# A change to a kernel

A Trainium2 kernel in Tile for eight cores. Each change is traced through the code before it is run; then its result is given, and at the end why.

## The inputs

From the reference program:

~~~python
kernel_name = 'mk_conv_preact_d1_conv_nchw256_8b64b0'
def setup_float32(seed: int = 0):
    np.random.seed(seed)
    _w = jnp.asarray
    def _rec_inputs():
        import jax
        import jax.numpy as jnp
        _gk = jax.random.key(0)
        x = 7.22e-05 + 1 * jax.random.normal(jax.random.fold_in(_gk, 1), (32, 256, 32, 32), jnp.float32)
        return x
    x = _rec_inputs()
    def _L0_conv_setup():
        import jax, jax.numpy as jnp
        import numpy as np
        N_HEADS = 8
        EMBED_C = 256
        OUT_C = 256
        MASK_CENTER = True
        def _to_multihead(t):
            B, C, S = t.shape
            return jnp.transpose(t.reshape(B, N_HEADS, C // N_HEADS, S), (0, 1, 3, 2))
        key = jax.random.key(0)
        ks = jax.random.split(key, 5)
        B, C, H, W = (32, 256, 32, 32)
        x = jax.random.normal(ks[0], (B, C, H, W), dtype=jnp.float32)
        s = 1.0 / np.sqrt(C)
        q_w = jax.random.normal(ks[1], (EMBED_C, C), dtype=jnp.float32) * s
        q_b = jax.random.normal(ks[2], (EMBED_C,), dtype=jnp.float32) * s
        kv_w = jax.random.normal(ks[3], (EMBED_C + OUT_C, C), dtype=jnp.float32) * s
        kv_b = jax.random.normal(ks[4], (EMBED_C + OUT_C,), dtype=jnp.float32) * s
        return {'x': x, 'q_w': q_w, 'q_b': q_b, 'kv_w': kv_w, 'kv_b': kv_b}
    _L0_conv_all = _L0_conv_setup()
    _L0_conv_in = {k: v for k, v in _L0_conv_all.items() if k in ('q_w', 'q_b', 'kv_w', 'kv_b', )}
    del _L0_conv_all
    return {
        "x": x,
        "L0_conv_q_w": _L0_conv_in["q_w"],
        "L0_conv_q_b": _L0_conv_in["q_b"],
        "L0_conv_kv_w": _L0_conv_in["kv_w"],
        "L0_conv_kv_b": _L0_conv_in["kv_b"],
    }
def setup_inputs():
    return {k: jnp.asarray(v).astype(jnp.bfloat16) for k, v in setup_float32(0).items()}
~~~

## The kernel

This version passes the check below.

~~~python
import concourse.bass as bass
import concourse.tile as tile
from concourse import mybir
BF = mybir.dt.bfloat16
F32 = mybir.dt.float32
ALU = mybir.AluOpType
ACTF = mybir.ActivationFunctionType
def input_shard_spec():
    return {"x": (("core_a", "core_b", "hbm"), None, None, None)}
def kernel(tc, ins, outs):
    nc = tc.nc
    x = ins["x"]
    out = outs[0]
    NI = x.shape[0]
    S = 1024
    CH = 256
    NC = S // CH
    xv = x[:, :, :, :].rearrange("b (t p) h w -> b p t (h w)", p=128)
    ov = out[:, :, :, :].rearrange("(r b) (t p) h w -> b t p r (h w)", b=NI, p=128)
    scale = 1.0 / float(32.0) ** 0.5
    from contextlib import ExitStack
    with ExitStack() as es:
        cpool = es.enter_context(tc.sbuf_pool(name="const", bufs=1))
        rpool = es.enter_context(tc.sbuf_pool(name="recv", bufs=1))
        xpool = es.enter_context(tc.sbuf_pool(name="x", bufs=1))
        qkv = es.enter_context(tc.sbuf_pool(name="qkv", bufs=2))
        ppool = es.enter_context(tc.sbuf_pool(name="p", bufs=6))
        wk = es.enter_context(tc.sbuf_pool(name="wk", bufs=2))
        sps = es.enter_context(tc.psum_pool(name="sps", bufs=3))
        ops = es.enter_context(tc.psum_pool(name="ops", bufs=2))
        recv = [[rpool.tile([128, 8, S], BF, name=f"rv{b}_{t}") for t in range(2)] for b in range(NI)]
        cc = es.enter_context(
            tc.collective(
                replica_groups=[list(range(8))],
                shared_outs=[recv[b][t][:] for b in range(NI) for t in range(2)],
                sems=2 * NI,
            )
        )
        xt = []
        for b in range(NI):
            xt.append(xpool.tile([128, 2, S], BF, name=f"x{b}"))
        nc.sync.dma_start(out=xt[0][:], in_=xv[0])
        wq = ppool.tile([128, 2, 256], BF, name="wq", tag="pt")
        nc.sync.dma_start(out=wq[:], in_=ins["L0_conv_q_w"][:, :].rearrange("(t p) c -> p t c", p=128))
        wkv = ppool.tile([128, 4, 256], BF, name="wkv", tag="pt")
        nc.sync.dma_start(out=wkv[:], in_=ins["L0_conv_kv_w"][:, :].rearrange("(t p) c -> p t c", p=128))
        bqk = cpool.tile([128, 4], BF, name="bqk")
        nc.sync.dma_start(out=bqk[:, 0:2], in_=ins["L0_conv_q_b"][:].rearrange("(t p) -> p t", p=128))
        nc.sync.dma_start(out=bqk[:, 2:4], in_=ins["L0_conv_kv_b"][0:256].rearrange("(t p) -> p t", p=128))
        bv1 = cpool.tile([1, 256], BF, name="bv1")
        nc.sync.dma_start(out=bv1[:], in_=ins["L0_conv_kv_b"][256:512].rearrange("(o c) -> o c", o=1))
        for b in range(1, NI):
            nc.sync.dma_start(out=xt[b][:], in_=xv[b])
        ones = cpool.tile([128, 128], BF, name="ones")
        nc.vector.memset(ones[:], 1.0)
        ident = cpool.tile([128, 128], BF, name="ident")
        nc.gpsimd.affine_select(out=ident[:], in_=ones[:, :128], pattern=[[-1, 128]], compare_op=ALU.is_equal,
                                fill=0.0, base=0, channel_multiplier=1)
        gtmp = cpool.tile([128, 128], F32, name="gtmp")
        nc.vector.memset(gtmp[:], 0.125)
        gmat = cpool.tile([128, 128], F32, name="gmat")
        nc.gpsimd.affine_select(out=gmat[:], in_=gtmp[:], pattern=[[-8, 16], [0, 8]], compare_op=ALU.is_ge,
                                fill=0.0, base=0, channel_multiplier=1)
        nc.gpsimd.affine_select(out=gmat[:], in_=gmat[:], pattern=[[8, 16], [0, 8]], compare_op=ALU.is_ge,
                                fill=0.0, base=7, channel_multiplier=-1)
        dsel = cpool.tile([128, NC, 32], BF, name="dsel")
        nc.vector.memset(dsel[:], 0.0)
        for c in range(NC):
            nc.vector.memset(dsel[:, c, c : c + 1], 1.0)
        rsel = cpool.tile([128, NC, 4, 32], BF, name="rsel")
        for c in range(NC):
            nc.gpsimd.affine_select(out=rsel[:, c], in_=ones[:, :128].rearrange("p (a b) -> p a b", a=4),
                                    pattern=[[-32, 4], [0, 32]], compare_op=ALU.is_equal,
                                    fill=0.0, base=-c, channel_multiplier=1)
        dinit = cpool.tile([128, CH], F32, name="dinit")
        nc.vector.memset(dinit[:], 1.0)
        for c in range(NC):
            lo = 1 if c == 0 else 0
            nc.gpsimd.affine_select(out=dinit[:, lo:],
                                    in_=dinit[:, lo:], pattern=[[0, CH - lo]], compare_op=ALU.not_equal,
                                    fill=0.0, base=-c, channel_multiplier=1)
            for h in range(1, 4):
                nc.gpsimd.affine_select(out=dinit[:, lo:], in_=dinit[:, lo:], pattern=[[0, CH - lo]],
                                        compare_op=ALU.not_equal, fill=0.0, base=-(c + 32 * h), channel_multiplier=1)
        neghalf = cpool.tile([128, 2], F32, name="neghalf")
        nc.vector.memset(neghalf[:], -0.5)
        wT = cpool.tile([128, 2, 768], BF, name="wT")
        for ct in range(2):
            tp = sps.tile([128, 768], BF, name="tp", tag="S")
            for o in range(6):
                src = wq[:, o, ct * 128 : ct * 128 + 128] if o < 2 else wkv[:, o - 2, ct * 128 : ct * 128 + 128]
                nc.tensor.transpose(tp[:, o * 128 : o * 128 + 128], src, ident[:])
            nc.vector.tensor_copy(wT[:, ct, :], tp[:])
        bvb = cpool.tile([128, 2, 256], BF, name="bvb")
        bp = sps.tile([128, 256], F32, name="bp", tag="S")
        nc.tensor.matmul(bp[:], lhsT=ones[0:1, 0:128], rhs=bv1[:], start=True, stop=True)
        for j in range(2):
            nc.vector.tensor_copy(bvb[:, j, :], bp[:])
        st_img = {}
        def prologue(b):
            D = {}
            def norm():
                stats = wk.tile([128, 2, 2, 6], F32, name="stats")
                mv = wk.tile([128, 2, 2], F32, name="mv")
                for t in range(2):
                    for k in range(2):
                        nc.vector.bn_stats(stats[:, t, k, :], xt[b][:, t, k * 512 : k * 512 + 512])
                    nc.vector.bn_aggr(mv[:, t, :], stats[:, t, :, :])
                sq = wk.tile([128, 2], F32, name="sq")
                nc.vector.tensor_tensor(sq[:], mv[:, :, 0], mv[:, :, 0], ALU.mult)
                nc.vector.scalar_tensor_tensor(mv[:, :, 1], mv[:, :, 1], 1e-5, sq[:], ALU.add, ALU.add)
                gp = sps.tile([128, 2, 2], F32, name="gp", tag="S")
                nc.tensor.matmul(gp[:], lhsT=gmat[:], rhs=mv[:], start=True, stop=True)
                gs = wk.tile([128, 2, 2], F32, name="gs")
                nc.vector.tensor_copy(gs[:], gp[:])
                sq2 = wk.tile([128, 2], F32, name="sq2")
                nc.vector.tensor_tensor(sq2[:], gs[:, :, 0], gs[:, :, 0], ALU.mult)
                var = wk.tile([128, 2], F32, name="var")
                nc.vector.tensor_tensor(var[:], gs[:, :, 1], sq2[:], ALU.subtract)
                nc.vector.tensor_scalar(var[:], var[:], 1e-5, None, ALU.max)
                rstd = wk.tile([128, 2], F32, name="rstd")
                nc.gpsimd.tensor_tensor(rstd[:], var[:], neghalf[:], ALU.pow)
                nmr = wk.tile([128, 2], F32, name="nmr")
                nc.vector.scalar_tensor_tensor(nmr[:], gs[:, :, 0], -1.0, rstd[:], ALU.mult, ALU.mult)
                xn = qkv.tile([128, 2, S], BF, name="xn", bufs=1)
                for t in range(2):
                    nc.vector.tensor_scalar(xn[:, t, :], xt[b][:, t, :], rstd[:, t : t + 1], nmr[:, t : t + 1],
                                            ALU.mult, ALU.add)
                D["xn"] = xn
                D["q"] = [qkv.tile([128, S], BF, name=f"q{t}") for t in range(2)]
                D["k"] = [qkv.tile([128, S], BF, name=f"k{t}") for t in range(2)]
                D["v"] = qkv.tile([128, 8, 256], BF, name="v")
            def qk(t, which):
                def f():
                    dst = D["q" if which == 0 else "k"][t]
                    pp = sps.tile([128, 2, 512], F32, name="pp", tag="S")
                    o = which * 256 + t * 128
                    for n in range(2):
                        for ct in range(2):
                            nc.tensor.matmul(pp[:, n, :], lhsT=wT[:, ct, o : o + 128],
                                             rhs=D["xn"][:, ct, n * 512 : n * 512 + 512],
                                             start=(ct == 0), stop=(ct == 1))
                    nc.vector.tensor_scalar(dst[:].rearrange("p (n f) -> p n f", n=2), pp[:],
                                            bqk[:, which * 2 + t : which * 2 + t + 1], None, ALU.add)
                return f
            def vv(m):
                def f():
                    pv = sps.tile([128, 2, 2, 256], F32, name="pv", tag="S")
                    for n in range(4):
                        kb = m * 4 + n
                        for ct in range(2):
                            nc.tensor.matmul(pv[:, n // 2, n % 2, :], lhsT=D["xn"][:, ct, kb * 128 : kb * 128 + 128],
                                             rhs=wT[:, ct, 512:768], start=(ct == 0), stop=(ct == 1))
                    for n in range(2):
                        nc.vector.tensor_tensor(D["v"][:, m * 4 + 2 * n : m * 4 + 2 * n + 2, :], pv[:, n], bvb[:], ALU.add)
                return f
            st_img[b] = D
            return [norm, qk(0, 1), qk(0, 0), vv(0), vv(1), qk(1, 1), qk(1, 0)]
        def emit_S(b, t, c, j):
            D = st_img[b]
            Q, K = D["q"][t], D["k"][t]
            diag = j == c
            w = 384 if diag else 512
            pts = []
            for g in range(2):
                sp = sps.tile([128, 2, 512], F32, name="sp", tag="S")
                for i in range(2):
                    for u in range(2):
                        h = 2 * g + u
                        kb = 2 * j + i
                        r = slice(32 * h, 32 * h + 32)
                        if diag and i == 1:
                            nc.tensor.matmul(sp[:, u, 256:384], lhsT=K[r, kb * 128 : kb * 128 + 128],
                                             rhs=Q[r, c * CH + 128 : c * CH + 256], start=True, stop=True)
                        else:
                            nc.tensor.matmul(sp[:, u, i * 256 : i * 256 + 256], lhsT=K[r, kb * 128 : kb * 128 + 128],
                                             rhs=Q[r, c * CH : c * CH + 256], start=True, stop=True)
                pt = ppool.tile([128, 2, 512], BF, name="pt")
                nc.scalar.activation(pt[:, :, :w], sp[:, :, :w], ACTF.Exp, scale=scale)
                if diag:
                    for i in range(2):
                        v = pt[:, :, i * 256 : i * 256 + 128]
                        nc.gpsimd.affine_select(out=v, in_=v, pattern=[[0, 2], [1, 128]], compare_op=ALU.is_ge,
                                                fill=0.0, base=-1, channel_multiplier=-1)
                pts.append(pt)
            return pts
        cur = {}
        def emit_PV(b, t, c, j, pts, first, last):
            D = st_img[b]
            V = D["v"]
            if first:
                cur["od"] = ops.tile([128, 2, CH], F32, name="od")
            od = cur["od"]
            diag = j == c
            for kind in range(2):
                for i in range(2):
                    for h in range(4):
                        kb = 2 * j + i
                        pt = pts[h // 2]
                        r = slice(32 * h, 32 * h + 32)
                        lhsT = V[:, kb, 128 * t + 32 * h : 128 * t + 32 * h + 32] if kind == 0 else dsel[:, c, :]
                        half = diag and i == 1
                        rhs = pt[:, h % 2, 256:384] if half else pt[:, h % 2, i * 256 : i * 256 + 256]
                        o = od[r, kind, 128:256] if half else od[r, kind, :]
                        nc.tensor.matmul(o, lhsT=lhsT, rhs=rhs, start=(first and kind == 0 and i == 0),
                                         stop=(last and kind == 1 and i == 1), skip_group_check=True,
                                         tile_position=(0, 32 * h))
            if last:
                if c == 0:
                    D["o", t] = wk.tile([128, NC, CH], BF, name="osb")
                    D["d", t] = wk.tile([128, CH], F32, name="dsb")
                osb, dsb = D["o", t], D["d", t]
                nc.vector.tensor_copy(osb[:, c, :], od[:, 0, :])
                nc.vector.tensor_tensor(dsb[:], od[:, 1, :], dinit[:] if c == 0 else dsb[:], ALU.add)
                if c == NC - 1:
                    rec = wk.tile([128, CH], F32, name="rec")
                    nc.vector.reciprocal(rec[:], dsb[:])
                    recb = wk.tile([128, CH], BF, name="recb")
                    nc.vector.tensor_copy(recb[:], rec[:])
                    rp = sps.tile([128, NC, CH], F32, name="rp", tag="S")
                    for cc_ in range(NC):
                        nc.tensor.matmul(rp[:, cc_, :], lhsT=rsel[:, cc_].rearrange("p a b -> p (a b)"), rhs=recb[:],
                                         start=True, stop=True)
                    at = osb
                    nc.vector.tensor_tensor(at[:], osb[:], rp[:], ALU.mult)
                    ot = wk.tile([128, S], BF, name="ot")
                    nc.gpsimd.tensor_tensor(ot[:], at[:].rearrange("p c f -> p (c f)"), xt[b][:, t, :], ALU.add)
                    inc = cc.remote_dma_broadcast_einops(recv[b][t][:], ot[:], remote_sem=cc.sems[2 * b + t],
                                                         repeat="R p f -> S p R f")
                    cc.wait_inc(cc.sems[2 * b + t], inc, acquire=[recv[b][t][:]])
                    nc.sync.dma_start(out=ov[b, t], in_=recv[b][t][:])
        for f in prologue(0):
            f()
        steps = []
        for b in range(NI):
            for t in range(2):
                for c in range(NC):
                    order = [c] + list(range(c))
                    for n, j in enumerate(order):
                        steps.append((b, t, c, j, n == 0, n == c))
        LAG = 2
        pend = []
        fill = []
        for n, (b, t, c, j, first, last) in enumerate(steps):
            m = n % 20
            if m == 0 and b + 1 < NI:
                fill = prologue(b + 1)
            pts = emit_S(b, t, c, j)
            pend.append((b, t, c, j, pts, first, last))
            if len(pend) > LAG:
                emit_PV(*pend.pop(0))
            if fill and m >= 2 and m % 2 == 0:
                fill.pop(0)()
        for p in pend:
            emit_PV(*p)
~~~

## The check

Each version is built for the chip and then run in the instruction-level simulator with its race detector on. The run must end, and the outputs must be finite and agree with the reference within bounds. A version can fail by a data race, a semaphore race, a deadlock, NaN or inf, wrong values, a read of memory that it has not written, or a refusal by the build. The simulator fills memory that was never written with NaN and refuses most reads of bytes that still belong to an earlier tile. Tile gives a tile its slot at its first write; tiles of one tag take their slots in the order in which the code first writes them, while other ready work may be reordered; a deadlock over slots is found when the kernel is built.

## Change 1, to the kernel above

~~~diff
--- before.py
+++ after.py
@@ -24,7 +24,7 @@
         rpool = es.enter_context(tc.sbuf_pool(name="recv", bufs=1))
         xpool = es.enter_context(tc.sbuf_pool(name="x", bufs=1))
         qkv = es.enter_context(tc.sbuf_pool(name="qkv", bufs=2))
-        ppool = es.enter_context(tc.sbuf_pool(name="p", bufs=6))
+        ppool = es.enter_context(tc.sbuf_pool(name="p", bufs=7))
         wk = es.enter_context(tc.sbuf_pool(name="wk", bufs=2))
         sps = es.enter_context(tc.psum_pool(name="sps", bufs=3))
         ops = es.enter_context(tc.psum_pool(name="ops", bufs=2))
@@ -33,13 +33,14 @@
             tc.collective(
                 replica_groups=[list(range(8))],
                 shared_outs=[recv[b][t][:] for b in range(NI) for t in range(2)],
-                sems=2 * NI,
+                sems=2 * NI - 1 + NC,
             )
         )
         xt = []
         for b in range(NI):
             xt.append(xpool.tile([128, 2, S], BF, name=f"x{b}"))
-        nc.sync.dma_start(out=xt[0][:], in_=xv[0])
+        nc.sync.dma_start(out=xt[0][:, 0, :], in_=xv[0][:, 0, :])
+        nc.scalar.dma_start(out=xt[0][:, 1, :], in_=xv[0][:, 1, :])
         wq = ppool.tile([128, 2, 256], BF, name="wq", tag="pt")
         nc.sync.dma_start(out=wq[:], in_=ins["L0_conv_q_w"][:, :].rearrange("(t p) c -> p t c", p=128))
         wkv = ppool.tile([128, 4, 256], BF, name="wkv", tag="pt")
@@ -96,160 +97,221 @@
         nc.tensor.matmul(bp[:], lhsT=ones[0:1, 0:128], rhs=bv1[:], start=True, stop=True)
         for j in range(2):
             nc.vector.tensor_copy(bvb[:, j, :], bp[:])
+        dones = cpool.tile([128, 32], BF, name="dones")
+        nc.vector.memset(dones[:], 1.0)
         st_img = {}
-        def prologue(b):
+        def norm_parts(b):
             D = {}
-            def norm():
-                stats = wk.tile([128, 2, 2, 6], F32, name="stats")
-                mv = wk.tile([128, 2, 2], F32, name="mv")
-                for t in range(2):
-                    for k in range(2):
-                        nc.vector.bn_stats(stats[:, t, k, :], xt[b][:, t, k * 512 : k * 512 + 512])
-                    nc.vector.bn_aggr(mv[:, t, :], stats[:, t, :, :])
+            st_img[b] = D
+            def alloc():
+                D["stats"] = wk.tile([128, 2, 2, 6], F32, name="stats")
+                D["mv"] = wk.tile([128, 2, 2], F32, name="mv")
+                D["q"] = [qkv.tile([128, S], BF, name=f"q{t}") for t in range(2)]
+                D["k"] = [qkv.tile([128, S], BF, name=f"k{t}") for t in range(2)]
+                D["v"] = qkv.tile([128, 8, 256], BF, name="v")
+            def st(t, k):
+                def f():
+                    if t == 0 and k == 0:
+                        alloc()
+                    nc.vector.bn_stats(D["stats"][:, t, k, :], xt[b][:, t, k * 512 : k * 512 + 512])
+                    if k == 1:
+                        nc.vector.bn_aggr(D["mv"][:, t, :], D["stats"][:, t, :, :])
+                return f
+            def chain():
+                mv = D["mv"]
                 sq = wk.tile([128, 2], F32, name="sq")
                 nc.vector.tensor_tensor(sq[:], mv[:, :, 0], mv[:, :, 0], ALU.mult)
                 nc.vector.scalar_tensor_tensor(mv[:, :, 1], mv[:, :, 1], 1e-5, sq[:], ALU.add, ALU.add)
-                gp = sps.tile([128, 2, 2], F32, name="gp", tag="S")
-                nc.tensor.matmul(gp[:], lhsT=gmat[:], rhs=mv[:], start=True, stop=True)
+                gp = aux()
+                nc.tensor.matmul(gp[:, 0:4], lhsT=gmat[:], rhs=mv[:].rearrange("p a b -> p (a b)"), start=True, stop=True)
                 gs = wk.tile([128, 2, 2], F32, name="gs")
-                nc.vector.tensor_copy(gs[:], gp[:])
+                D["gs"] = gs
+                nc.vector.tensor_copy(gs[:].rearrange("p a b -> p (a b)"), gp[:, 0:4])
                 sq2 = wk.tile([128, 2], F32, name="sq2")
                 nc.vector.tensor_tensor(sq2[:], gs[:, :, 0], gs[:, :, 0], ALU.mult)
                 var = wk.tile([128, 2], F32, name="var")
                 nc.vector.tensor_tensor(var[:], gs[:, :, 1], sq2[:], ALU.subtract)
                 nc.vector.tensor_scalar(var[:], var[:], 1e-5, None, ALU.max)
                 rstd = wk.tile([128, 2], F32, name="rstd")
+                D["rstd"] = rstd
                 nc.gpsimd.tensor_tensor(rstd[:], var[:], neghalf[:], ALU.pow)
-                nmr = wk.tile([128, 2], F32, name="nmr")
-                nc.vector.scalar_tensor_tensor(nmr[:], gs[:, :, 0], -1.0, rstd[:], ALU.mult, ALU.mult)
-                xn = qkv.tile([128, 2, S], BF, name="xn", bufs=1)
-                for t in range(2):
-                    nc.vector.tensor_scalar(xn[:, t, :], xt[b][:, t, :], rstd[:, t : t + 1], nmr[:, t : t + 1],
-                                            ALU.mult, ALU.add)
-                D["xn"] = xn
-                D["q"] = [qkv.tile([128, S], BF, name=f"q{t}") for t in range(2)]
-                D["k"] = [qkv.tile([128, S], BF, name=f"k{t}") for t in range(2)]
-                D["v"] = qkv.tile([128, 8, 256], BF, name="v")
-            def qk(t, which):
+            def xn(n):
                 def f():
-                    dst = D["q" if which == 0 else "k"][t]
-                    pp = sps.tile([128, 2, 512], F32, name="pp", tag="S")
-                    o = which * 256 + t * 128
-                    for n in range(2):
-                        for ct in range(2):
-                            nc.tensor.matmul(pp[:, n, :], lhsT=wT[:, ct, o : o + 128],
-                                             rhs=D["xn"][:, ct, n * 512 : n * 512 + 512],
-                                             start=(ct == 0), stop=(ct == 1))
-                    nc.vector.tensor_scalar(dst[:].rearrange("p (n f) -> p n f", n=2), pp[:],
-                                            bqk[:, which * 2 + t : which * 2 + t + 1], None, ALU.add)
+                    if n == 0:
+                        D["nmr"] = wk.tile([128, 2], F32, name="nmr")
+                        nc.vector.scalar_tensor_tensor(D["nmr"][:], D["gs"][:, :, 0], -1.0, D["rstd"][:], ALU.mult, ALU.mult)
+                        D["xn"] = qkv.tile([128, 2, S], BF, name="xn", bufs=1)
+                    sl = slice(n * 512, n * 512 + 512)
+                    for t in range(2):
+                        nc.vector.tensor_scalar(D["xn"][:, t, sl], xt[b][:, t, sl], D["rstd"][:, t : t + 1],
+                                                D["nmr"][:, t : t + 1], ALU.mult, ALU.add)
                 return f
-            def vv(m):
-                def f():
-                    pv = sps.tile([128, 2, 2, 256], F32, name="pv", tag="S")
-                    for n in range(4):
-                        kb = m * 4 + n
-                        for ct in range(2):
-                            nc.tensor.matmul(pv[:, n // 2, n % 2, :], lhsT=D["xn"][:, ct, kb * 128 : kb * 128 + 128],
-                                             rhs=wT[:, ct, 512:768], start=(ct == 0), stop=(ct == 1))
-                    for n in range(2):
-                        nc.vector.tensor_tensor(D["v"][:, m * 4 + 2 * n : m * 4 + 2 * n + 2, :], pv[:, n], bvb[:], ALU.add)
-                return f
-            st_img[b] = D
-            return [norm, qk(0, 1), qk(0, 0), vv(0), vv(1), qk(1, 1), qk(1, 0)]
-        def emit_S(b, t, c, j):
+            return [st(0, 0), st(0, 1), st(1, 0), st(1, 1), chain, xn(0), xn(1)]
+        def aux():
+            return ops.tile([128, 512], F32, name="aux", tag="od")
+        def qk(b, which, t, n, eng="v"):
+            def f():
+                D = st_img[b]
+                dst = D["q" if which == 0 else "k"][t]
+                pp = aux()
+                o = which * 256 + t * 128
+                sl = slice(n * 512, n * 512 + 512)
+                for ct in range(2):
+                    nc.tensor.matmul(pp[:], lhsT=wT[:, ct, o : o + 128], rhs=D["xn"][:, ct, sl],
+                                     start=(ct == 0), stop=(ct == 1))
+                bias = bqk[:, which * 2 + t : which * 2 + t + 1]
+                if eng == "v":
+                    nc.vector.tensor_scalar(dst[:, sl], pp[:], bias, None, ALU.add)
+                else:
+                    nc.scalar.activation(dst[:, sl], pp[:], ACTF.Identity, bias=bias)
+            return f
+        def vv(b, m):
+            def f():
+                D = st_img[b]
+                pp = aux()
+                for n in range(2):
+                    kb = 2 * m + n
+                    for ct in range(2):
+                        nc.tensor.matmul(pp[:, n * 256 : n * 256 + 256], lhsT=D["xn"][:, ct, kb * 128 : kb * 128 + 128],
+                                         rhs=wT[:, ct, 512:768], start=(ct == 0), stop=(ct == 1))
+                nc.vector.tensor_tensor(D["v"][:, 2 * m : 2 * m + 2, :], pp[:].rearrange("p (a b) -> p a b", a=2),
+                                        bvb[:], ALU.add)
+            return f
+        def emit_S(b, t, c, kb):
             D = st_img[b]
             Q, K = D["q"][t], D["k"][t]
-            diag = j == c
-            w = 384 if diag else 512
-            pts = []
-            for g in range(2):
-                sp = sps.tile([128, 2, 512], F32, name="sp", tag="S")
-                for i in range(2):
-                    for u in range(2):
-                        h = 2 * g + u
-                        kb = 2 * j + i
-                        r = slice(32 * h, 32 * h + 32)
-                        if diag and i == 1:
-                            nc.tensor.matmul(sp[:, u, 256:384], lhsT=K[r, kb * 128 : kb * 128 + 128],
-                                             rhs=Q[r, c * CH + 128 : c * CH + 256], start=True, stop=True)
-                        else:
-                            nc.tensor.matmul(sp[:, u, i * 256 : i * 256 + 256], lhsT=K[r, kb * 128 : kb * 128 + 128],
-                                             rhs=Q[r, c * CH : c * CH + 256], start=True, stop=True)
-                pt = ppool.tile([128, 2, 512], BF, name="pt")
-                nc.scalar.activation(pt[:, :, :w], sp[:, :, :w], ACTF.Exp, scale=scale)
-                if diag:
-                    for i in range(2):
-                        v = pt[:, :, i * 256 : i * 256 + 128]
-                        nc.gpsimd.affine_select(out=v, in_=v, pattern=[[0, 2], [1, 128]], compare_op=ALU.is_ge,
-                                                fill=0.0, base=-1, channel_multiplier=-1)
-                pts.append(pt)
-            return pts
+            off = 128 if kb == 2 * c + 1 else 0
+            w = CH - off
+            sp = sps.tile([128, 4, CH], F32, name="sp", tag="S")
+            pt = ppool.tile([128, 4, CH], BF, name="pt")
+            for h in range(4):
+                r = slice(32 * h, 32 * h + 32)
+                nc.tensor.matmul(sp[:, h, off:], lhsT=K[r, kb * 128 : kb * 128 + 128],
+                                 rhs=Q[r, c * CH + off : c * CH + CH], start=True, stop=True)
+            nc.scalar.activation(pt[:, :, off:], sp[:, :, off:], ACTF.Exp, scale=scale)
+            if kb >= 2 * c:
+                v = pt[:, :, off : off + 128]
+                nc.gpsimd.affine_select(out=v, in_=v, pattern=[[0, 4], [1, 128]], compare_op=ALU.is_ge,
+                                        fill=0.0, base=-1, channel_multiplier=-1)
+            return pt
         cur = {}
-        def emit_PV(b, t, c, j, pts, first, last):
+        late = []
+        def emit_PV(slot, pt, now):
+            b, t, c, kb, first, last, direct = slot
             D = st_img[b]
             V = D["v"]
             if first:
-                cur["od"] = ops.tile([128, 2, CH], F32, name="od")
+                cur["od"] = ops.tile([128, 2, CH], F32, name="od", tag="od")
             od = cur["od"]
-            diag = j == c
+            off = 128 if kb == 2 * c + 1 else 0
             for kind in range(2):
-                for i in range(2):
-                    for h in range(4):
-                        kb = 2 * j + i
-                        pt = pts[h // 2]
-                        r = slice(32 * h, 32 * h + 32)
-                        lhsT = V[:, kb, 128 * t + 32 * h : 128 * t + 32 * h + 32] if kind == 0 else dsel[:, c, :]
-                        half = diag and i == 1
-                        rhs = pt[:, h % 2, 256:384] if half else pt[:, h % 2, i * 256 : i * 256 + 256]
-                        o = od[r, kind, 128:256] if half else od[r, kind, :]
-                        nc.tensor.matmul(o, lhsT=lhsT, rhs=rhs, start=(first and kind == 0 and i == 0),
-                                         stop=(last and kind == 1 and i == 1), skip_group_check=True,
-                                         tile_position=(0, 32 * h))
-            if last:
+                for h in range(4):
+                    r = slice(32 * h, 32 * h + 32)
+                    if kind == 0:
+                        lhsT = V[:, kb, 128 * t + 32 * h : 128 * t + 32 * h + 32]
+                    else:
+                        lhsT = dones[:] if direct else dsel[:, c, :]
+                    nc.tensor.matmul(od[r, kind, off:], lhsT=lhsT, rhs=pt[:, h, off:],
+                                     start=(first and kind == 0), stop=(last and kind == 1), skip_group_check=True,
+                                     tile_position=(0, 32 * h))
+            if not last:
+                return
+            if direct:
+                sl = slice(c * CH, c * CH + CH)
+                rd = wk.tile([128, CH], F32, name="rd", tag="rec")
                 if c == 0:
-                    D["o", t] = wk.tile([128, NC, CH], BF, name="osb")
-                    D["d", t] = wk.tile([128, CH], F32, name="dsb")
-                osb, dsb = D["o", t], D["d", t]
-                nc.vector.tensor_copy(osb[:, c, :], od[:, 0, :])
-                nc.vector.tensor_tensor(dsb[:], od[:, 1, :], dinit[:] if c == 0 else dsb[:], ALU.add)
-                if c == NC - 1:
-                    rec = wk.tile([128, CH], F32, name="rec")
-                    nc.vector.reciprocal(rec[:], dsb[:])
-                    recb = wk.tile([128, CH], BF, name="recb")
-                    nc.vector.tensor_copy(recb[:], rec[:])
-                    rp = sps.tile([128, NC, CH], F32, name="rp", tag="S")
-                    for cc_ in range(NC):
-                        nc.tensor.matmul(rp[:, cc_, :], lhsT=rsel[:, cc_].rearrange("p a b -> p (a b)"), rhs=recb[:],
-                                         start=True, stop=True)
-                    at = osb
-                    nc.vector.tensor_tensor(at[:], osb[:], rp[:], ALU.mult)
-                    ot = wk.tile([128, S], BF, name="ot")
-                    nc.gpsimd.tensor_tensor(ot[:], at[:].rearrange("p c f -> p (c f)"), xt[b][:, t, :], ALU.add)
-                    inc = cc.remote_dma_broadcast_einops(recv[b][t][:], ot[:], remote_sem=cc.sems[2 * b + t],
+                    nc.vector.tensor_scalar(od[:, 1, 0:1], od[:, 1, 0:1], 1.0, None, ALU.add)
+                nc.vector.reciprocal(rd[:], od[:, 1, :])
+                at = wk.tile([128, CH], BF, name="atd", tag="recb")
+                nc.vector.tensor_tensor(at[:], od[:, 0, :], rd[:], ALU.mult)
+                ot = wk.tile([128, CH], BF, name="otd", tag="dsb")
+                nc.vector.tensor_tensor(ot[:], at[:], xt[b][:, t, sl], ALU.add)
+                sem = cc.sems[2 * b + t + c]
+                dst = recv[b][t][:, :, sl]
+                inc = cc.remote_dma_broadcast_einops(dst, ot[:], remote_sem=sem, repeat="R p f -> S p R f")
+                cc.wait_inc(sem, inc, acquire=[dst])
+                nc.sync.dma_start(out=ov[b, t][:, :, sl], in_=dst)
+                return
+            if c == 0:
+                D["o", t] = wk.tile([128, NC, CH], BF, name="osb")
+                D["d", t] = wk.tile([128, CH], F32, name="dsb")
+            osb, dsb = D["o", t], D["d", t]
+            nc.vector.tensor_copy(osb[:, c, :], od[:, 0, :])
+            nc.vector.tensor_tensor(dsb[:], od[:, 1, :], dinit[:] if c == 0 else dsb[:], ALU.add)
+            if c == NC - 1:
+                G = {}
+                def rcp(n):
+                    def f():
+                        if n == 0:
+                            G["rec"] = wk.tile([128, CH], F32, name="rec")
+                            G["recb"] = wk.tile([128, CH], BF, name="recb")
+                        sl = slice(n * 128, n * 128 + 128)
+                        nc.vector.reciprocal(G["rec"][:, sl], dsb[:, sl])
+                        nc.vector.tensor_copy(G["recb"][:, sl], G["rec"][:, sl])
+                    return f
+                def rpb(n):
+                    def f():
+                        rp = aux()
+                        for i in range(2):
+                            nc.tensor.matmul(rp[:, i * 256 : i * 256 + 256],
+                                             lhsT=rsel[:, 2 * n + i].rearrange("p a b -> p (a b)"),
+                                             rhs=G["recb"][:], start=True, stop=True)
+                        o2 = osb[:, 2 * n : 2 * n + 2, :].rearrange("p c f -> p (c f)")
+                        nc.vector.tensor_tensor(o2, o2, rp[:], ALU.mult)
+                        sl = slice(n * 512, n * 512 + 512)
+                        nc.gpsimd.tensor_tensor(o2, o2, xt[b][:, t, sl], ALU.add)
+                    return f
+                def send():
+                    sem = cc.sems[2 * b + t]
+                    inc = cc.remote_dma_broadcast_einops(recv[b][t][:], osb[:].rearrange("p c f -> p (c f)"), remote_sem=sem,
                                                          repeat="R p f -> S p R f")
-                    cc.wait_inc(cc.sems[2 * b + t], inc, acquire=[recv[b][t][:]])
+                    cc.wait_inc(sem, inc, acquire=[recv[b][t][:]])
                     nc.sync.dma_start(out=ov[b, t], in_=recv[b][t][:])
-        for f in prologue(0):
-            f()
-        steps = []
+                late.extend([(now + 1, rcp(0)), (now + 2, rcp(1)), (now + 4, rpb(0)), (now + 6, rpb(1)), (now + 9, send)])
+        E = mybir.EngineType
+        es.enter_context(tc.manual_schedule(engines={E.PE, E.DVE, E.Activation, E.Pool}))
+        slots = []
         for b in range(NI):
             for t in range(2):
-                for c in range(NC):
-                    order = [c] + list(range(c))
-                    for n, j in enumerate(order):
-                        steps.append((b, t, c, j, n == 0, n == c))
-        LAG = 2
+                direct = b == NI - 1 and t == 1
+                for c in range(NC - 1, -1, -1) if direct else range(NC):
+                    order = [2 * c, 2 * c + 1] + list(range(2 * c))
+                    for n, kb in enumerate(order):
+                        slots.append((b, t, c, kb, n == 0, n == len(order) - 1, direct))
+        parts = norm_parts(0)
+        for f in parts[:6]:
+            f()
+        qk(0, 1, 0, 0)()
+        qk(0, 0, 0, 0, "a")()
+        late.extend([(0, vv(0, 0)), (1, parts[6]), (2, vv(0, 1)), (3, qk(0, 1, 0, 1)), (4, qk(0, 0, 0, 1)),
+                     (6, vv(0, 2)), (8, vv(0, 3))])
+        late.extend([(10 + 2 * i, qk(0, 1 - i % 2, 1, i // 2)) for i in range(4)])
+        for b in range(1, NI):
+            o = 40 * (b - 1) + (8 if b == 1 else 0)
+            late.extend([(o + 5 + i, f) for i, f in enumerate(norm_parts(b))])
+            o = 40 * (b - 1) + (21 if b == 1 else 13)
+            units = [qk(b, 1, 0, 0), qk(b, 0, 0, 0), vv(b, 0), qk(b, 1, 0, 1), qk(b, 0, 0, 1), vv(b, 1), vv(b, 2),
+                     vv(b, 3), qk(b, 1, 1, 0), qk(b, 0, 1, 0), qk(b, 1, 1, 1), qk(b, 0, 1, 1)]
+            late.extend([(o + 2 * i, f) for i, f in enumerate(units)])
+        LAG = 4
         pend = []
-        fill = []
-        for n, (b, t, c, j, first, last) in enumerate(steps):
-            m = n % 20
-            if m == 0 and b + 1 < NI:
-                fill = prologue(b + 1)
-            pts = emit_S(b, t, c, j)
-            pend.append((b, t, c, j, pts, first, last))
+        def run_late(n):
+            due = [e for e in late if e[0] <= n]
+            for e in due:
+                late.remove(e)
+            for e in sorted(due, key=lambda e: e[0]):
+                e[1]()
+        for n, slot in enumerate(slots):
+            b, t, c, kb = slot[:4]
+            pend.append((slot, emit_S(b, t, c, kb)))
             if len(pend) > LAG:
-                emit_PV(*pend.pop(0))
-            if fill and m >= 2 and m % 2 == 0:
-                fill.pop(0)()
-        for p in pend:
-            emit_PV(*p)
+                emit_PV(*pend.pop(0), n)
+            run_late(n)
+        n = len(slots)
+        while pend:
+            emit_PV(*pend.pop(0), n)
+            run_late(n)
+            n += 1
+        while late:
+            run_late(n)
+            n += 1
~~~

### Trace

1. Hunks in order.
   - `ppool` goes to 7 slots of 2 KiB (tag "pt").
   - `sems` becomes `2 * NI - 1 + NC`.
   - The load of `xt[0]` is split over the sync and scalar queues.
   - `dones` [128,32] is added.
   - `norm` is cut into parts, and `gp`, `pp`, `pv` and `rp` become one-bank `aux()` tiles on tag "od" (2 banks).
   - `qk` works in halves, one of them evacuated by ScalarE. `vv` works per two key blocks.
   - `emit_S` handles one key block and four heads in `sp` [128,4,256].
   - `emit_PV` handles one key block, with a direct path for b=3, t=1.
   - The division and the send become `late` items, `manual_schedule` covers four engines, and LAG is 4.

2. Space. "pt" grows by 2048 bytes and `dones` by 64 bytes. The removed `ot` [128,1024] BF gives back 2 x 2048. The tiles `rd`, `atd` and `otd` share the tags "rec", "recb" and "dsb" and are no larger than the tiles already there. SBUF therefore shrinks by 1984 bytes. PSUM is 3 x 2 banks for "S" plus 2 x 1 for "od", which is 8. It fits.

3. Semaphores. NI = 32/8 = 4, so 8 - 1 + 4 = 11. Ordinary sends use 2b+t, 0 to 6. The direct sends use `2 * b + t + c` = 7+c, 7 to 10. Each index serves exactly one send in the code and one `cc.wait_inc`, so no other send's increments can meet that wait.

4. Is everything written before it is read for b=0? Each t has 2+4+6+8 = 20 slots.
   - Before the loop, `parts[:6]` gives `xn` columns 0:512, and the two `qk` calls give K and Q columns 0:512 for t=0. Chunks 0 and 1 (slots 0 to 5) need no more than that.
   - `parts[6]` runs at n=1, K's second half at 3 and Q's at 4. Chunk 2 starts at slot 6.
   - V blocks 0-1, 2-3, 4-5 and 6-7 come at n=0, 2, 6 and 8. Their PV readers start at n=4, 6, 10 and 16.
   - The t=1 halves come at 10, 12, 14 and 16, before slot 20.

   The order holds.

5. A middle image and the last. For b=1 the norm parts run at 13 to 19. The single `xn` slot is rewritten at 18, after its last b=0 reader at 16. The units run at 21 to 43: t=0 and V are done by 35, before slot 40, and t=1 by 43, before slot 60. For b=3 the units run at 93 to 115, before slot 120. `xn` is rewritten at 90, after b=2's last unit at 75. No tile is read early.

6. Can slots deadlock under the fixed order? At most five `pt` tiles are alive against seven slots. One `od` accumulates while each `aux` is written and evacuated inside one function, so two banks suffice. When a new `od` starts, the previous one has already been evacuated in the code. The third `osb` is first written near n=45, and the first is sent at n=32. Every wait points to an instruction earlier in the code, so no cycle appears.

7. Values in the direct path. `dones` puts the denominator on all 32 rows of each head, so `rd` needs no `rsel` spread. Query 0 has no key, because the mask keeps f-p-1 >= 0. Its denominator 0 becomes 1 through `nc.vector.tensor_scalar(od[:, 1, 0:1], od[:, 1, 0:1], 1.0, None, ALU.add)` at c=0. The product has one PSUM input, `od[:, 0, :]`, as VectorE allows.

8. Accumulation in `od`. The first key block is 2c, full width, with `start` on kind 0 only. Each head lies in its own quadrant, so its start clears that quadrant's bits, and kind 1 then overwrites. Block 2c+1 adds to columns 128:256 only. The sums are right. The left half of its `pt` is never written, but PV reads `pt[:, h, off:]`, so it is never read.

9. ScalarE evacuates one `qk` with `bias=bias`, a bf16 [128,1] column. The Trainium skill describes per-partition pointer operands there but does not say which dtypes ScalarE's bias takes. Nothing printed decides it, and it stays a small risk of refusal.

10. Which array tiles write which banks in `emit_S`?
    - The operands are `lhsT=K[r, ...]` and `rhs=Q[r, ...]` with r = 32h:32h+32, a contraction of 32 partitions. Head h therefore lands in row tile 32h.
    - The output `sp[:, h, off:]` starts at byte 1024h. Heads 0 and 1 share the first 2 KiB bank of the slot, and heads 2 and 3 share the second, over all four quadrants.

11. What did the removed lines do? They wrote `sp[:, u, i * 256 : i * 256 + 256]` with h = 2g+u, and a u step of 512 fp32 is exactly one bank. Bank u of a tile was written by one head only, so consecutive matmuls from different row tiles went to different banks. The change drops that separation.

12. Does anything order head 0's write against head 1's? Both are TensorE instructions issued back to back in the `for h in range(4)` loop, with no reader between them. The Trainium skill's page on TensorE states that matmuls on distinct row groups run concurrently, starting about 4 ns apart. Its page on PSUM states that different row tiles may not access one bank at the same time, and that such writes into one bank and quadrant raise a collision. Completion in program order does not help, because the streams of 256 columns overlap. `manual_schedule` fixes issue order only, and Tile gives two TensorE instructions queue order, which is not enough across row tiles.

13. First trip: slot 0, kb=0, off=0. Heads 0 and 1 each stream 256 columns into bank 0 of the slot, and heads 2 and 3 do the same in bank 1. Slot 1 (kb=1, off=128) streams 128 columns with the same pairing. All 160 slots repeat it. A collision was measured from 4 fp32 columns upward, so these widths are well inside the range.

14. Remaining places. PV matmuls contract over 128 partitions at `tile_position=(0, 32 * h)`. Those are column tiles on disjoint partitions, which may share a bank. `vv` and `rpb` put two full-array groups in one bank one after the other, each complete or non-accumulating, so the bits do no harm. The direct sends write disjoint column slices of `recv`, each with its own acquire.

15. Weighing. Slots, semaphores, write order and values close. The one open hazard that rests on printed lines is the pair of heads from different row tiles writing one PSUM bank unordered, and it is met at the very first score step. The bias dtype is a lesser doubt. The forecast is a PSUM bank conflict between the matmuls of heads 0 and 1. A pass remains possible if the check does not model overlap between row tiles.

Verdict before the run: it fails with a data race (chance of passing: 30 in 100).

### Result

The version failed with a data race.

~~~text
concourse.bass_interp.WorkerRaceCondition: Worker process crashed during simulation: 1 (exit code 1), 2 (exit code 1), 3 (exit code 1), 4 (exit code 1), 5 (exit code 1), 7 (exit code 1), 8 (exit code 1)
Worker 1 raised bass_rust.PsumBankConflict: PSUM bank conflict (core 0): PE WRITE(sp_253) and the earlier PE WRITE(sp_253) both use PSUM bank 0, partitions 0-31, and nothing orders them: the earlier instruction is PE instruction #37 and engine PE is only synchronized with PE instructions through #35. PSUM collision: two Tensor Engine matmuls from different row tiles (stationary operands at SBUF partitions 0 and 32, tiling mode 32x128) write the same PSUM bank quadrant (partitions 0-127 and 0-127) without ordering. The PE array runs different row tiles of one tiling mode concurrently; on trn2 t [cut]
Prior Instruction I-255 :  PE Matmult wait:S[Activation_88]>=1 out=[dt.float32@sp_253_set:[[1024, 128], [1, 256]]] in=[dt.bfloat16@q0_215_set:[[1024, 32], [1, 256]], dt.bfloat16@k0_217_set:[[1024, 32], [1, 128]]] start_tensor_calc=True stop_tensor_calc=True tile_size=(32, 128) tile_position=(0, 0) ldweights=False  layer=timed_kernel
Current Instruction I-256 :  PE Matmult out=[dt.float32@sp_253_set+256:[[1024, 128], [1, 256]]] in=[dt.bfloat16@q0_215_set+32768:[[1024, 32], [1, 256]], dt.bfloat16@k0_217_set+32768:[[1024, 32], [1, 128]]] start_tensor_calc=True stop_tensor_calc=True tile_size=(32, 128) tile_position=(32, 0) ldweights=False  layer=timed_kernel
Prior Instruction Traceback:
File "kernel.py", line 306, in kernel
pend.append((slot, emit_S(b, t, c, kb)))
File "kernel.py", line 189, in emit_S
nc.tensor.matmul(sp[:, h, off:], lhsT=K[r, kb * 128 : kb * 128 + 128],
~~~

## Trying a fix

Step 12 already found this fault. I-255 and I-256 are heads 0 and 1 of slot 0, tile_position (0, 0) and (32, 0), both writing `sp_253` in bank 0. The second starts at +256. The message is cut after "on trn2 t".

~~~diff
--- before.py
+++ after.py
@@ -181,17 +181,23 @@
             D = st_img[b]
             Q, K = D["q"][t], D["k"][t]
-            off = 128 if kb == 2 * c + 1 else 0
-            w = CH - off
-            sp = sps.tile([128, 4, CH], F32, name="sp", tag="S")
-            pt = ppool.tile([128, 4, CH], BF, name="pt")
-            for h in range(4):
-                r = slice(32 * h, 32 * h + 32)
-                nc.tensor.matmul(sp[:, h, off:], lhsT=K[r, kb * 128 : kb * 128 + 128],
-                                 rhs=Q[r, c * CH + off : c * CH + CH], start=True, stop=True)
-            nc.scalar.activation(pt[:, :, off:], sp[:, :, off:], ACTF.Exp, scale=scale)
-            if kb >= 2 * c:
-                v = pt[:, :, off : off + 128]
-                nc.gpsimd.affine_select(out=v, in_=v, pattern=[[0, 4], [1, 128]], compare_op=ALU.is_ge,
-                                        fill=0.0, base=-1, channel_multiplier=-1)
+            j, g = divmod(kb, 2)
+            diag = j == c
+            w = 384 if diag else 512
+            sp = sps.tile([128, 2, 512], F32, name="sp", tag="S")
+            pt = ppool.tile([128, 2, 512], BF, name="pt")
+            for i in range(2):
+                off = 128 if diag and i == 1 else 0
+                k0 = (2 * j + i) * 128
+                for u in range(2):
+                    h = 2 * g + u
+                    r = slice(32 * h, 32 * h + 32)
+                    nc.tensor.matmul(sp[:, u, i * CH : i * CH + CH - off], lhsT=K[r, k0 : k0 + 128],
+                                     rhs=Q[r, c * CH + off : c * CH + CH], start=True, stop=True)
+            nc.scalar.activation(pt[:, :, :w], sp[:, :, :w], ACTF.Exp, scale=scale)
+            if diag:
+                for i in range(2):
+                    v = pt[:, :, i * CH : i * CH + 128]
+                    nc.gpsimd.affine_select(out=v, in_=v, pattern=[[0, 2], [1, 128]], compare_op=ALU.is_ge,
+                                            fill=0.0, base=-1, channel_multiplier=-1)
             return pt
         cur = {}
@@ -204,15 +210,21 @@
                 cur["od"] = ops.tile([128, 2, CH], F32, name="od", tag="od")
             od = cur["od"]
-            off = 128 if kb == 2 * c + 1 else 0
+            j, g = divmod(kb, 2)
+            diag = j == c
+            final = j == max(c - 1, 0)
             for kind in range(2):
-                for h in range(4):
-                    r = slice(32 * h, 32 * h + 32)
-                    if kind == 0:
-                        lhsT = V[:, kb, 128 * t + 32 * h : 128 * t + 32 * h + 32]
-                    else:
-                        lhsT = dones[:] if direct else dsel[:, c, :]
-                    nc.tensor.matmul(od[r, kind, off:], lhsT=lhsT, rhs=pt[:, h, off:],
-                                     start=(first and kind == 0), stop=(last and kind == 1), skip_group_check=True,
-                                     tile_position=(0, 32 * h))
+                for i in range(2):
+                    off = 128 if diag and i == 1 else 0
+                    for u in range(2):
+                        h = 2 * g + u
+                        r = slice(32 * h, 32 * h + 32)
+                        if kind == 0:
+                            lhsT = V[:, 2 * j + i, 128 * t + 32 * h : 128 * t + 32 * h + 32]
+                        else:
+                            lhsT = dones[:] if direct else dsel[:, c, :]
+                        nc.tensor.matmul(od[r, kind, off:], lhsT=lhsT, rhs=pt[:, u, i * CH : i * CH + CH - off],
+                                         start=(diag and kind == 0 and i == 0),
+                                         stop=(final and kind == 1 and i == 1), skip_group_check=True,
+                                         tile_position=(0, 32 * h))
             if not last:
                 return
~~~

Each slot now takes two heads and two key blocks, so one row tile writes each bank of `sp`, and the Exp separates reuses of it. Slot counts, tile sizes and the 160 steps stay. Each head still starts `od` once, in its own quadrant. V blocks now arrive in pairs, which the `vv` times cover. The remaining risk is a fault in the sends or the direct path that this early stop hid. Chance of passing: 82 in 100.

The patched version passed the check.

The run confirms that the race is gone and that no second fault stops the patched version in this check; it was not run on a chip. The patch cures the fault with no added wait. It gives up the slot of one key block and four heads: a slot now holds two key blocks and two heads, so its PV needs two V blocks at once.

## Why change 1 failed

The deciding rule is in the message and in the Trainium skill's PSUM page: different row tiles may not write one bank at the same time, and software must order them. Before the change, the u step of one full bank in `sp[:, u, i * 256 : i * 256 + 256]` left each bank of a tile to one head.

On a chip. The same page measured error 1004 for such writes at 4 or more fp32 columns, and these have 128 or 256.

The trace in hindsight. The forecast was right. Steps 10 to 13 decided it.

Step 10 has one false number: "starts at byte 1024h" holds only for off = 0. With off = 128 the write starts at byte 1024h + 512. The bank pairing is unchanged.

Recounted and found right: 1984 bytes saved, semaphores 0 to 10, 160 slots, the `late` times for images 0 to 3, and `osb` sent at 32 before its slot is rewritten at 45. The patched version keeps these counts and passes.

Step 9's doubt over the bf16 `bias=bias` did not come true. The patched version keeps that line and passes, so the build and the simulator accept it.

To carry over. When a change re-lays a PSUM tile that matmuls from different row tiles write, compute which 2 KiB bank and which partition quadrants each row tile writes. Unordered matmuls from different row tiles of one tiling mode must not share a bank in the same quadrant, and TensorE issue order does not replace that. Where they write the same quadrants, as here, they need different banks or an order between them that software ensures.
